# On-chip regrouping of the RNN and LSTM input products, parity-double-buffered y and xl tiles, a loop unrolled by two, and a single-DMA x row load

A Trainium2 kernel in raw Bass, reviewed for correctness before it was run.

## The reference

~~~python
import numpy as np
import jax
import jax.numpy as jnp
def _softmax(x, axis=-1):
    return jax.nn.softmax(x, axis=axis)
def _gelu(x):
    return jax.nn.gelu(x, approximate=True)
def _silu(x):
    return jax.nn.silu(x)
def _sigmoid(x):
    return jax.nn.sigmoid(x)
def _layernorm(x, axis=-1, eps=1e-05):
    m = jnp.mean(x, axis=axis, keepdims=True)
    v = jnp.var(x, axis=axis, keepdims=True)
    return (x - m) / jnp.sqrt(v + eps)
def _scatter_add(tgt, idx, src, axis=0):
    return tgt.at[idx].add(src)
def _segment_sum(src, seg, n):
    return jax.ops.segment_sum(src, seg, n)
kernel_name = 'mk_cond_resid_d2_seqx_r2_a05498'
def setup_inputs(seed: int=0):
    np.random.seed(seed)
    _w = jnp.asarray
    def _rec_inputs():
        import jax
        import jax.numpy as jnp
        _rk = jax.random.key(seed)
        x = -0.000125 + 0.9999 * jax.random.normal(jax.random.fold_in(_rk, 1), (32, 128, 512), jnp.float32)
        _lenS = 128 - jax.random.randint(jax.random.fold_in(_rk, 7), (32,), 0, max(1, 128 // 4) + 1, jnp.int32)
        _lenS2 = 128 - jax.random.randint(jax.random.fold_in(_rk, 8), (32,), 0, max(1, 128 // 4) + 1, jnp.int32)
        cond_1024 = -0.00493535 + 1.00056 * jax.random.normal(jax.random.fold_in(_rk, 11), (32, 512), jnp.float32)
        return (x, cond_1024)
    x, cond_1024 = _rec_inputs()
    def _L0_cond_setup():
        import jax, jax.numpy as jnp
        import numpy as np
        N, T, D, H = (64, 256, 512, 512)
        key = jax.random.key(seed)
        k1, k2, k3, k4 = jax.random.split(key, 4)
        x = jax.random.normal(k1, (N, T, D), dtype=jnp.float32)
        h0 = jax.random.normal(k2, (N, H), dtype=jnp.float32)
        Wx = jax.random.normal(k3, (D, H), dtype=jnp.float32) / np.sqrt(D)
        Wh = jax.random.normal(k4, (H, H), dtype=jnp.float32) / np.sqrt(H)
        b = jnp.zeros((H,), dtype=jnp.float32)
        return {'x': x, 'h0': h0, 'Wx': Wx, 'Wh': Wh, 'b': b}
    _L0_cond_all = _L0_cond_setup()
    _L0_cond_in = {k: v for k, v in _L0_cond_all.items() if k in ('Wx', 'Wh', 'b')}
    del _L0_cond_all
    def _L1_cond_setup():
        import jax, jax.numpy as jnp
        import numpy as np
        import math
        N, T, D, H = (64, 256, 512, 512)
        key = jax.random.key(seed)
        k1, k2, k3, k4 = jax.random.split(key, 4)
        x = jax.random.normal(k1, (N, T, D), dtype=jnp.float32)
        h0 = jax.random.normal(k2, (N, H), dtype=jnp.float32)
        Wx = jax.random.normal(k3, (D, 4 * H), dtype=jnp.float32) / math.sqrt(D)
        Wh = jax.random.normal(k4, (H, 4 * H), dtype=jnp.float32) / math.sqrt(H)
        b = jnp.zeros((4 * H,), dtype=jnp.float32)
        return {'x': x, 'h0': h0, 'Wx': Wx, 'Wh': Wh, 'b': b}
    _L1_cond_all = _L1_cond_setup()
    _L1_cond_in = {k: v for k, v in _L1_cond_all.items() if k in ('Wx', 'Wh', 'b')}
    del _L1_cond_all
    return {'x': x, 'cond_1024': cond_1024, 'L0_cond_Wx': _L0_cond_in['Wx'], 'L0_cond_Wh': _L0_cond_in['Wh'], 'L0_cond_b': _L0_cond_in['b'], 'L1_cond_Wx': _L1_cond_in['Wx'], 'L1_cond_Wh': _L1_cond_in['Wh'], 'L1_cond_b': _L1_cond_in['b']}
def reference(x, cond_1024, L0_cond_Wx, L0_cond_Wh, L0_cond_b, L1_cond_Wx, L1_cond_Wh, L1_cond_b):
    import jax
    import jax.numpy as jnp
    def _L0_cond_ref(x, h0, Wx, Wh, b):
        import jax, jax.numpy as jnp
        import numpy as np
        N, T, D, H = (64, 256, 512, 512)
        xW = jnp.einsum('ntd,dh->nth', x, Wx) + b
        xW_t = jnp.swapaxes(xW, 0, 1)
        def step(prev_h, xw):
            next_h = jnp.tanh(prev_h @ Wh + xw)
            return (next_h, next_h)
        _, h_t = jax.lax.scan(step, h0, xW_t)
        return jnp.swapaxes(h_t, 0, 1)
    def _L1_cond_ref(x, h0, Wx, Wh, b):
        import jax, jax.numpy as jnp
        import numpy as np
        import math
        N, T, D, H = (64, 256, 512, 512)
        Hdim = h0.shape[1]
        xW = jnp.einsum('ntd,dg->ntg', x, Wx) + b
        def step(carry, xw_t):
            prev_h, prev_c = carry
            a = xw_t + prev_h @ Wh
            i = jax.nn.sigmoid(a[:, :Hdim])
            f = jax.nn.sigmoid(a[:, Hdim:2 * Hdim])
            o = jax.nn.sigmoid(a[:, 2 * Hdim:3 * Hdim])
            g = jnp.tanh(a[:, 3 * Hdim:])
            next_c = f * prev_c + i * g
            next_h = o * jnp.tanh(next_c)
            return ((next_h, next_c), next_h)
        c0 = jnp.zeros_like(h0)
        _, hs = jax.lax.scan(step, (h0, c0), jnp.swapaxes(xW, 0, 1))
        return jnp.swapaxes(hs, 0, 1)
    x = x + _L0_cond_ref(x, cond_1024, L0_cond_Wx, L0_cond_Wh, L0_cond_b)
    x = x + _L1_cond_ref(x, cond_1024, L1_cond_Wx, L1_cond_Wh, L1_cond_b)
    return x
_drawn_inputs = setup_inputs
def setup_inputs(seed=0):
    import zlib
    import numpy as np
    out = dict(_drawn_inputs(seed))
    spreads = {'L0_cond_b': (0.0, 0.1), 'L1_cond_b': (0.0, 0.295)}
    factors = {}
    for name, (base, spread) in spreads.items():
        noise = np.random.default_rng([zlib.crc32(name.encode()), seed]).standard_normal(out[name].shape)
        drawn = base * np.exp(spread * noise) if base else spread * noise
        out[name] = jnp.asarray(drawn.astype(out[name].dtype))
    for name, factor in factors.items():
        out[name] = (out[name] * factor).astype(out[name].dtype)
    return out
~~~

## The kernel before

This version passed the check below.

~~~python
from contextlib import ExitStack
import concourse.bass as bass
from concourse import mybir
ALU = mybir.AluOpType
ACT = mybir.ActivationFunctionType
F32 = mybir.dt.float32
F32R = mybir.dt.float32r
P = 128
TG = 4
STAGES = 5
DMA = 16
def rnn_lstm_kernel(nc, x, h0, WxR, WhR, bR, WxL, WhL, bL, out):
    B, T, D = x.shape
    H = WhR.shape[0]
    J = H // P
    G = WhL.shape[1] // H
    GU = G * P
    NG = T // TG
    assert D == H and B * J == P and TG * B == P and J == TG and GU == 512
    ctx = ExitStack()
    with ctx:
        def sb(name, shape, dt=F32):
            return ctx.enter_context(nc.sbuf_tensor(name, shape, dt))
        def bank(name):
            return ctx.enter_context(nc.psum_tensor(name, [P, 512], F32))
        def sem(name):
            return ctx.enter_context(nc.semaphore(name))
        wxl_hi = sb("wxl_hi", [P, J, G * H], F32R)
        wxl_lo = sb("wxl_lo", [P, J, G * H], F32R)
        whl = sb("whl", [P, J, G * H])
        wxr_hi = sb("wxr_hi", [P, J, H], F32R)
        wxr_lo = sb("wxr_lo", [P, J, H], F32R)
        whr = sb("whr", [P, J, H])
        bias_l = sb("bias_l", [P, J, G, P])
        bias_r = sb("bias_r", [P, H])
        ident = sb("ident", [P, P])
        x_rows = sb("x_rows", [P, D])
        xT_hi = sb("xT_hi", [P, J, P], F32R)
        xT_lo = sb("xT_lo", [P, J, P], F32R)
        xT = sb("xT", [P, J, TG, B])
        yT = sb("yT", [P, J, TG, B])
        yT_hi = sb("yT_hi", [P, J, P], F32R)
        yT_lo = sb("yT_lo", [P, J, P], F32R)
        xr_rows = sb("xr_rows", [P, H])
        xr_sliced = sb("xr_sliced", [P, TG, P])
        xl_rows = sb("xl_rows", [P, J, GU])
        xl_sliced = sb("xl_sliced", [P, TG, GU])
        x_sliced = sb("x_sliced", [P, TG, P])
        y_new = sb("y_new", [P, TG, P])
        y_mid = sb("y_mid", [P, TG, P])
        y_old = sb("y_old", [P, TG, P])
        result = sb("result", [P, TG, P])
        h0_sliced = sb("h0_sliced", [P, P])
        pre_r = sb("pre_r", [P, P])
        h_r = sb("h_r", [P, P])
        hT_r = sb("hT_r", [P, J, B])
        pre_l = sb("pre_l", [P, GU])
        gates = sb("gates", [P, GU])
        fc = sb("fc", [P, P])
        ig = sb("ig", [P, P])
        c = sb("c", [P, P])
        tanh_c = sb("tanh_c", [P, P])
        h_l = sb("h_l", [P, P])
        hT_l = sb("hT_l", [P, J, B])
        stage = [xl_rows, xl_sliced]
        ps_l = bank("ps_l")
        ps_r = bank("ps_r")
        ps_tr = bank("ps_tr")
        ps_tl = bank("ps_tl")
        ps_xt = bank("ps_xt")
        ps_xr = bank("ps_xr")
        ps_xl = [bank("ps_xl0"), bank("ps_xl1")]
        s_h0 = sem("h0_loaded")
        s_wxr = sem("wxr_loaded")
        s_whr = sem("whr_loaded")
        s_wxl = [sem("wxl_loaded0"), sem("wxl_loaded1")]
        s_whl = sem("whl_loaded")
        s_bias_r = sem("bias_r_loaded")
        s_bias_l = sem("bias_l_loaded")
        s_ident0 = sem("ident_zeroed")
        s_ident = sem("ident_ready")
        s_c0 = sem("c_zeroed")
        w_hi = sem("weights_high")
        w_split = sem("weights_split")
        x_rows_in = sem("x_rows_in")
        x_sliced_in = sem("x_sliced_in")
        x_T = sem("x_transposed")
        xT_high = sem("xT_high")
        xT_split = sem("xT_split")
        xT_whole = sem("xT_whole")
        xr_mm = sem("xr_product")
        xr_out = sem("xr_evacuated")
        xr_moved = sem("xr_moved")
        rnn_mm = sem("rnn_product")
        rnn_pre = sem("rnn_preactivation")
        rnn_h = sem("rnn_h")
        rnn_T = sem("rnn_h_transposed")
        rnn_hT = sem("rnn_hT")
        y_done = sem("y_step")
        yT_done = sem("yT_step")
        yT_high = sem("yT_high")
        yT_split = sem("yT_split")
        y_mid_ready = sem("y_new_to_mid")
        y_shift = sem("y_mid_to_old")
        xl_mm = sem("xl_product")
        xl_out = sem("xl_evacuated")
        xl_moved = sem("xl_moved")
        lstm_mm = sem("lstm_product")
        lstm_pre = sem("lstm_preactivation")
        lstm_act = sem("lstm_activation")
        lstm_fc = sem("lstm_products_of_c")
        lstm_c = sem("lstm_c")
        lstm_h = sem("lstm_h")
        lstm_T = sem("lstm_h_transposed")
        lstm_hT = sem("lstm_hT")
        out_done = sem("out_step")
        stored = sem("out_stored")
        FIRST_FULL, LAST_FULL = STAGES, NG - 2
        def schedule(eng, step):
            for n in range(FIRST_FULL):
                step(n, n)
            with eng.Fori(FIRST_FULL, LAST_FULL + 1) as n:
                step(n, FIRST_FULL)
            for n in range(LAST_FULL + 1, NG + STAGES - 1):
                step(n, n)
        def works(at, stage_of):
            return 0 <= at - stage_of < NG
        def wait(eng, s, value):
            if not (isinstance(value, int) and value <= 0):
                eng.wait_ge(s, value)
        def sliced_dram(t, first):
            v = t.rearrange("b t (j u) -> j b t u", j=J)
            return [v[j, :, bass.ds(first, TG), :] for j in range(J)]
        block = ctx.enter_context(nc.Block())
        @block.sync
        def _(sp):
            def load_x_rows(group):
                for t in range(TG):
                    src = x.rearrange("b t d -> t b d")[bass.ds(group * TG + t, 1), :, :]
                    sp.dma_start(x_rows[t * B:(t + 1) * B, :], src.rearrange("t b d -> (t b) d")).then_inc(x_rows_in, DMA)
            def load_x_sliced(group):
                for j, src in enumerate(sliced_dram(x, group * TG)):
                    sp.dma_start(x_sliced[j * B:(j + 1) * B, :, :], src).then_inc(x_sliced_in, DMA)
            def load_wxl(k):
                sp.dma_start(stage[(k + 1) % 2][:, :, :].rearrange("p a n -> p (a n)"),
                             WxL[k * P:(k + 1) * P, :]).then_inc(s_wxl[k % 2], DMA)
            def store(group):
                sp.wait_ge(out_done, TG * (group + 1))
                for j, dst in enumerate(sliced_dram(out, group * TG)):
                    sp.dma_start(dst, result[j * B:(j + 1) * B, :, :]).then_inc(stored, DMA)
            def shift_old(n):
                sp.wait_ge(y_mid_ready, DMA * (n - 2))
                sp.dma_start(y_old[:, :, :], y_mid[:, :, :]).then_inc(y_shift, DMA)
            load_x_rows(0)
            for j in range(J):
                sp.dma_start(h0_sliced[j * B:(j + 1) * B, :], h0[:, j * P:(j + 1) * P]).then_inc(s_h0, DMA)
            sp.dma_start(stage[0][:, :, :], WxR.rearrange("(k p) n -> p k n", p=P)).then_inc(s_wxr, DMA)
            sp.dma_start(whr[:, :, :], WhR.rearrange("(k p) n -> p k n", p=P)).then_inc(s_whr, DMA)
            sp.dma_start(bias_r[:, :], bass.AP(tensor=bR.tensor, offset=0, ap=[[0, P], [1, H]])).then_inc(s_bias_r, DMA)
            for j in range(J):
                sp.dma_start(bias_l[:, j, :, :], bass.AP(tensor=bL.tensor, offset=j * P, ap=[[0, P], [H, G], [1, P]])
                             ).then_inc(s_bias_l, DMA)
            load_wxl(0)
            sp.wait_ge(w_split, 1)
            load_wxl(1)
            sp.dma_start(whl[:, :, :], WhL.rearrange("(k p) n -> p k n", p=P)).then_inc(s_whl, DMA)
            def body(n, at):
                if at == 2:
                    for k in (2, 3):
                        sp.wait_ge(w_split, k)
                        load_wxl(k)
                if works(at, 1):
                    wait(sp, y_done, (n - 1) * TG)
                    load_x_sliced(n - 1)
                if works(at, 3):
                    for j in range(J):
                        if j == 0 and works(at, 4):
                            sp.wait_ge(lstm_pre, 2 * TG * (n - 3))
                        if j == J - 1:
                            if works(at, 4):
                                store(n - 4)
                            shift_old(n)
                        sp.wait_ge(xl_out, J * (n - 3) + j + 1)
                        for t in range(TG):
                            sp.dma_start(xl_sliced[j * B:(j + 1) * B, t, :], xl_rows[t * B:(t + 1) * B, j, :]
                                         ).then_inc(xl_moved, DMA)
                elif works(at, 4):
                    store(n - 4)
                if works(at, 2):
                    if works(at, 3):
                        sp.wait_ge(y_shift, DMA * (n - 2))
                    sp.wait_ge(y_done, TG * (n - 1))
                    sp.dma_start(y_mid[:, :, :], y_new[:, :, :]).then_inc(y_mid_ready, DMA)
                if works(at + 1, 0):
                    sp.wait_ge(x_T, J * (n + 1))
                    load_x_rows(n + 1)
                if works(at, 1):
                    if works(at, 2):
                        sp.wait_ge(rnn_pre, TG * (n - 1))
                    sp.wait_ge(xr_out, n)
                    for t in range(TG):
                        for j in range(J):
                            sp.dma_start(xr_sliced[j * B:(j + 1) * B, t, :],
                                         xr_rows[t * B:(t + 1) * B, j * P:(j + 1) * P]).then_inc(xr_moved, DMA)
            schedule(sp, body)
            sp.wait_ge(stored, DMA * J * NG)
        def per_step(step):
            def body(n, at):
                for t in range(TG):
                    step(n, at, t)
            return body
        @block.gpsimd
        def _(pool):
            nc.gpsimd.memset(ident[:, :], 0.0).then_inc(s_ident0, 1)
            pool.wait_ge(s_ident0, 1)
            nc.gpsimd.affine_select(out=ident[:, :], in_=ident[:, :], compare_op=ALU.not_equal, fill=1.0, base=0,
                                    pattern=[[-1, P]], channel_multiplier=1).then_inc(s_ident, 1)
            def step(n, at, t):
                if works(at, 4):
                    s = (n - 4) * TG + t
                    if t == 0:
                        wait(pool, stored, DMA * J * (n - 4))
                        pool.wait_ge(y_shift, DMA * (n - 3))
                    pool.wait_ge(lstm_h, s + 1)
                    nc.gpsimd.tensor_tensor(result[:, t, :], y_old[:, t, :], h_l[:, :], ALU.add).then_inc(out_done, 1)
                if works(at, 2):
                    s = (n - 2) * TG + t
                    if t == 0:
                        pool.wait_ge(x_sliced_in, DMA * J * (n - 1))
                        wait(pool, y_mid_ready, DMA * (n - 2))
                    pool.wait_ge(rnn_h, s + 1)
                    nc.gpsimd.tensor_tensor(y_new[:, t, :], x_sliced[:, t, :], h_r[:, :], ALU.add).then_inc(y_done, 1)
                    if t == 0:
                        pool.wait_ge(xT_whole, n - 1)
                        wait(pool, yT_split, n - 2)
                    pool.wait_ge(rnn_hT, s + 2)
                    nc.gpsimd.tensor_tensor(yT[:, :, t, :], xT[:, :, t, :], hT_r[:, :, :], ALU.add).then_inc(yT_done, 1)
                if t == TG - 1:
                    if works(at, 1):
                        pool.wait_ge(xT_split, n)
                        if works(at, 2):
                            pool.wait_ge(yT_done, (n - 1) * TG)
                        nc.gpsimd.tensor_tensor(xT[:, :, :, :].rearrange("p k t b -> p (k t b)"),
                                                xT_hi[:, :, :].bitcast(F32).rearrange("p k m -> p (k m)"),
                                                xT_lo[:, :, :].bitcast(F32).rearrange("p k m -> p (k m)"),
                                                ALU.add).then_inc(xT_whole, 1)
            schedule(pool, per_step(step))
        @block.scalar
        def _(act):
            def split_high(loaded, value, src, dst):
                act.wait_ge(loaded, value)
                nc.scalar.activation(dst, src, ACT.Copy).then_inc(w_hi, 1)
            split_high(s_wxr, DMA, stage[0][:, :, :], wxr_hi[:, :, :])
            act.wait_ge(rnn_T, 1)
            nc.scalar.activation(hT_r[:, :, :].rearrange("p k b -> p (k b)"), ps_tr[:, 0:P], ACT.Copy).then_inc(rnn_hT, 1)
            def step(n, at, t):
                if works(at, 4):
                    s = (n - 4) * TG + t
                    act.wait_ge(lstm_pre, 2 * s + 1)
                    nc.scalar.activation(gates[:, 0:2 * P], pre_l[:, 0:2 * P], ACT.Sigmoid).then_inc(lstm_act, 1)
                    act.wait_ge(lstm_pre, 2 * s + 2)
                    nc.scalar.activation(gates[:, 3 * P:GU], pre_l[:, 3 * P:GU], ACT.Tanh).then_inc(lstm_act, 1)
                    nc.scalar.activation(gates[:, 2 * P:3 * P], pre_l[:, 2 * P:3 * P], ACT.Sigmoid).then_inc(lstm_act, 1)
                    act.wait_ge(lstm_c, s + 1)
                    nc.scalar.activation(tanh_c[:, :], c[:, :], ACT.Tanh).then_inc(lstm_act, 1)
                if works(at, 2):
                    s = (n - 2) * TG + t
                    act.wait_ge(rnn_pre, s + 1)
                    wait(act, y_done, s)
                    nc.scalar.activation(h_r[:, :], pre_r[:, :], ACT.Tanh).then_inc(rnn_h, 1)
                    act.wait_ge(rnn_T, s + 2)
                    wait(act, yT_done, s)
                    nc.scalar.activation(hT_r[:, :, :].rearrange("p k b -> p (k b)"), ps_tr[:, 0:P],
                                         ACT.Copy).then_inc(rnn_hT, 1)
                if at == 2:
                    split_high(s_wxl[t % 2], DMA * (t // 2 + 1), stage[(t + 1) % 2][:, :, :].rearrange("p a n -> p (a n)"),
                               wxl_hi[:, t, :])
                if t == TG - 1:
                    if works(at, 2):
                        act.wait_ge(yT_done, (n - 1) * TG)
                        if works(at, 3):
                            act.wait_ge(xl_mm, (n - 2) * J)
                        nc.scalar.activation(yT_hi[:, :, :].rearrange("p k m -> p (k m)"),
                                             yT[:, :, :, :].rearrange("p k t b -> p (k t b)"), ACT.Copy).then_inc(yT_high, 1)
                    if works(at, 0):
                        act.wait_ge(x_T, (n + 1) * J)
                        if works(at, 1):
                            act.wait_ge(xr_mm, n)
                            act.wait_ge(xT_whole, n)
                        nc.scalar.activation(xT_hi[:, :, :].rearrange("p k m -> p (k m)"), ps_xt[:, :],
                                             ACT.Copy).then_inc(xT_high, 1)
            schedule(act, per_step(step))
        @block.vector
        def _(dve):
            nc.vector.memset(c[:, :], 0.0).then_inc(s_c0, 1)
            def split_low(src, high, dst):
                return nc.vector.tensor_tensor(dst, src, high.bitcast(F32), ALU.subtract)
            dve.wait_ge(w_hi, 1)
            split_low(stage[0][:, :, :], wxr_hi[:, :, :], wxr_lo[:, :, :]).then_inc(w_split, 1)
            dve.wait_ge(rnn_hT, 1)
            nc.vector.tensor_copy(hT_l[:, :, :], hT_r[:, :, :]).then_inc(lstm_hT, 1)
            dve.wait_ge(s_bias_r, DMA)
            dve.wait_ge(s_bias_l, DMA * J)
            def step(n, at, t):
                if works(at, 4):
                    s = (n - 4) * TG + t
                    if at == 4 and t == 0:
                        dve.wait_ge(s_c0, 1)
                    if t == 0:
                        dve.wait_ge(xl_moved, DMA * J * TG * (n - 3))
                    dve.wait_ge(lstm_mm, s + 1)
                    for half in (0, 1):
                        cols = slice(half * 2 * P, (half + 1) * 2 * P)
                        nc.vector.tensor_tensor(pre_l[:, cols], ps_l[:, cols], xl_sliced[:, t, cols],
                                                ALU.add).then_inc(lstm_pre, 1)
                    dve.wait_ge(lstm_act, 4 * s + 1)
                    nc.vector.tensor_tensor(fc[:, :], gates[:, P:2 * P], c[:, :], ALU.mult).then_inc(lstm_fc, 1)
                    dve.wait_ge(lstm_act, 4 * s + 2)
                    nc.vector.tensor_tensor(ig[:, :], gates[:, 0:P], gates[:, 3 * P:GU], ALU.mult).then_inc(lstm_fc, 1)
                    dve.wait_ge(lstm_fc, 2 * s + 2)
                    nc.vector.tensor_tensor(c[:, :], fc[:, :], ig[:, :], ALU.add).then_inc(lstm_c, 1)
                if works(at, 2):
                    s = (n - 2) * TG + t
                    if t == 0:
                        dve.wait_ge(xr_moved, DMA * J * TG * (n - 1))
                    dve.wait_ge(rnn_mm, s + 1)
                    nc.vector.tensor_tensor(pre_r[:, :], ps_r[:, 0:P], xr_sliced[:, t, :], ALU.add).then_inc(rnn_pre, 1)
                if works(at, 4):
                    s = (n - 4) * TG + t
                    dve.wait_ge(lstm_act, 4 * s + 4)
                    wait(dve, out_done, s)
                    nc.vector.tensor_tensor(h_l[:, :], gates[:, 2 * P:3 * P], tanh_c[:, :], ALU.mult).then_inc(lstm_h, 1)
                    dve.wait_ge(lstm_T, s + 1)
                    nc.vector.tensor_copy(hT_l[:, :, :].rearrange("p k b -> p (k b)"), ps_tl[:, 0:P]).then_inc(lstm_hT, 1)
                if works(at, 3):
                    dve.wait_ge(xl_mm, (n - 3) * J + t + 1)
                    nc.vector.tensor_tensor(xl_rows[:, t, :], ps_xl[t % 2][:, :],
                                            bias_l[:, t, :, :].rearrange("p g u -> p (g u)"), ALU.add).then_inc(xl_out, 1)
                if at == 2:
                    dve.wait_ge(w_hi, t + 2)
                    split_low(stage[(t + 1) % 2][:, :, :].rearrange("p a n -> p (a n)"), wxl_hi[:, t, :],
                              wxl_lo[:, t, :]).then_inc(w_split, 1)
                if t == TG - 1:
                    if works(at, 1):
                        dve.wait_ge(xr_mm, n)
                        nc.vector.tensor_tensor(xr_rows[:, :], ps_xr[:, :], bias_r[:, :], ALU.add).then_inc(xr_out, 1)
                    if works(at, 2):
                        dve.wait_ge(yT_high, n - 1)
                        split_low(yT[:, :, :, :].rearrange("p k t b -> p (k t b)"),
                                  yT_hi[:, :, :].rearrange("p k m -> p (k m)"),
                                  yT_lo[:, :, :].rearrange("p k m -> p (k m)")).then_inc(yT_split, 1)
                    if works(at, 0):
                        dve.wait_ge(xT_high, n + 1)
                        split_low(ps_xt[:, :], xT_hi[:, :, :].rearrange("p k m -> p (k m)"),
                                  xT_lo[:, :, :].rearrange("p k m -> p (k m)")).then_inc(xT_split, 1)
            schedule(dve, per_step(step))
        @block.tensor
        def _(pe):
            def recurrent(ps, hT, w, cols):
                for k in range(J):
                    for j in range(J):
                        last = nc.tensor.matmul(ps[j * B:(j + 1) * B, 0:cols], hT[:, k, :], w(k, j),
                                                start=(k == 0), stop=(k == J - 1))
                return last
            def whr_slice(k, j):
                return whr[:, k, j * P:(j + 1) * P]
            def whl_slice(k, j):
                return whl[:, k, :].rearrange("p (g j u) -> p j g u", j=J, u=P)[:, j, :, :]
            def wxl_slice(w, k, j):
                return w[:, k, :].rearrange("p (g j u) -> p j g u", j=J, u=P)[:, j, :, :]
            def input_product(ps, hi, lo, w_high, w_low, k):
                nc.tensor.matmul(ps[:, :], hi, w_high, start=(k == 0), stop=False)
                nc.tensor.matmul(ps[:, :], lo, w_high, start=False, stop=False)
                return nc.tensor.matmul(ps[:, :], hi, w_low, start=False, stop=(k == J - 1))
            pe.wait_ge(s_ident, 1)
            pe.wait_ge(s_h0, DMA * J)
            nc.tensor.transpose(ps_tr[:, 0:P], h0_sliced[:, :], ident[:, :]).then_inc(rnn_T, 1)
            def step(n, at, t):
                if works(at, 4):
                    s = (n - 4) * TG + t
                    if at == 4 and t == 0:
                        pe.wait_ge(s_whl, DMA)
                    pe.wait_ge(lstm_hT, s + 1)
                    recurrent(ps_l, hT_l, whl_slice, GU).then_inc(lstm_mm, 1)
                if works(at, 2):
                    s = (n - 2) * TG + t
                    if at == 2 and t == 0:
                        pe.wait_ge(s_whr, DMA)
                    pe.wait_ge(rnn_hT, s + 1)
                    recurrent(ps_r, hT_r, whr_slice, P).then_inc(rnn_mm, 1)
                if works(at, 3):
                    if at == 3 and t == 0:
                        pe.wait_ge(w_split, 1 + J)
                    if t == 0:
                        pe.wait_ge(yT_split, n - 2)
                    if at > 3 or t >= 2:
                        pe.wait_ge(xl_out, (n - 3) * J + t - 1)
                    for k in (0, 1):
                        input_product(ps_xl[t % 2], yT_hi[:, k, :], yT_lo[:, k, :],
                                      wxl_slice(wxl_hi, k, t), wxl_slice(wxl_lo, k, t), k)
                if works(at, 2):
                    pe.wait_ge(rnn_h, s + 1)
                    nc.tensor.transpose(ps_tr[:, 0:P], h_r[:, :], ident[:, :]).then_inc(rnn_T, 1)
                if works(at, 3):
                    for k in (2, 3):
                        last = input_product(ps_xl[t % 2], yT_hi[:, k, :], yT_lo[:, k, :],
                                             wxl_slice(wxl_hi, k, t), wxl_slice(wxl_lo, k, t), k)
                    last.then_inc(xl_mm, 1)
                if works(at, 4):
                    pe.wait_ge(lstm_h, (n - 4) * TG + t + 1)
                    nc.tensor.transpose(ps_tl[:, 0:P], h_l[:, :], ident[:, :]).then_inc(lstm_T, 1)
                if works(at, 1):
                    if at == 1 and t == 0:
                        pe.wait_ge(w_split, 1)
                    if t == 0:
                        pe.wait_ge(xT_split, n)
                        wait(pe, xr_out, n - 1)
                    last = input_product(ps_xr, xT_hi[:, t, :], xT_lo[:, t, :], wxr_hi[:, t, :], wxr_lo[:, t, :], t)
                    if t == TG - 1:
                        last.then_inc(xr_mm, 1)
                if works(at, 0):
                    if t == 0:
                        pe.wait_ge(x_rows_in, DMA * TG * (n + 1))
                        wait(pe, xT_split, n)
                    nc.tensor.transpose(ps_xt[:, t * P:(t + 1) * P], x_rows[:, t * P:(t + 1) * P], ident[:, :]
                                        ).then_inc(x_T, 1)
            schedule(pe, per_step(step))
_INS = ["x", "cond_1024", "L0_cond_Wx", "L0_cond_Wh", "L0_cond_b", "L1_cond_Wx", "L1_cond_Wh", "L1_cond_b"]
def kernel(**inputs):
    import numpy as np
    import concourse.bacc as bacc
    from concourse.bass_utils import run_bass_kernel_spmd
    nc = bacc.Bacc("TRN2", target_bir_lowering=False, num_devices=1)
    arrays, args = {}, []
    for name in _INS:
        a = np.ascontiguousarray(inputs[name])
        arrays[f"in_{name}"] = a
        args.append(nc.dram_tensor(f"in_{name}", a.shape, mybir.dt.from_np(a.dtype), kind="ExternalInput").ap())
    shape = inputs["x"].shape
    out = nc.dram_tensor("out_0", shape, F32, kind="ExternalOutput").ap()
    rnn_lstm_kernel(nc, *args, out)
    r = run_bass_kernel_spmd(nc, [arrays], core_ids=[0])
    return r.results[0]["out_0"]
~~~

## The change

The change removes the SBUF-to-SBUF DMAs that regrouped the input products from (time, batch) rows to (hidden-slice, batch) rows. VectorE and GpSimd now write their results straight into the target 32-partition block. The y_new/y_mid/y_old chain becomes two buffers chosen by step parity, and xl_sliced also gets two, so the steady loop is unrolled by two to keep the parity static. ScalarE takes over evacuating the RNN product bank, and the x rows of a group arrive in one DMA instead of four.

~~~diff
--- before.py
+++ after.py
@@ -42,14 +42,11 @@
         yT_hi = sb("yT_hi", [P, J, P], F32R)
         yT_lo = sb("yT_lo", [P, J, P], F32R)
         xr_rows = sb("xr_rows", [P, H])
         xr_sliced = sb("xr_sliced", [P, TG, P])
-        xl_rows = sb("xl_rows", [P, J, GU])
-        xl_sliced = sb("xl_sliced", [P, TG, GU])
+        xl_sliced = [sb("xl_sliced0", [P, TG, GU]), sb("xl_sliced1", [P, TG, GU])]
         x_sliced = sb("x_sliced", [P, TG, P])
-        y_new = sb("y_new", [P, TG, P])
-        y_mid = sb("y_mid", [P, TG, P])
-        y_old = sb("y_old", [P, TG, P])
+        y_sliced = [sb("y_sliced0", [P, TG, P]), sb("y_sliced1", [P, TG, P])]
         result = sb("result", [P, TG, P])
         h0_sliced = sb("h0_sliced", [P, P])
         pre_r = sb("pre_r", [P, P])
         h_r = sb("h_r", [P, P])
@@ -61,9 +58,9 @@
         c = sb("c", [P, P])
         tanh_c = sb("tanh_c", [P, P])
         h_l = sb("h_l", [P, P])
         hT_l = sb("hT_l", [P, J, B])
-        stage = [xl_rows, xl_sliced]
+        stage = xl_sliced
         ps_l = bank("ps_l")
         ps_r = bank("ps_r")
         ps_tr = bank("ps_tr")
         ps_tl = bank("ps_tl")
@@ -99,13 +96,10 @@
         y_done = sem("y_step")
         yT_done = sem("yT_step")
         yT_high = sem("yT_high")
         yT_split = sem("yT_split")
-        y_mid_ready = sem("y_new_to_mid")
-        y_shift = sem("y_mid_to_old")
         xl_mm = sem("xl_product")
         xl_out = sem("xl_evacuated")
-        xl_moved = sem("xl_moved")
         lstm_mm = sem("lstm_product")
         lstm_pre = sem("lstm_preactivation")
         lstm_act = sem("lstm_activation")
         lstm_fc = sem("lstm_products_of_c")
@@ -118,10 +112,12 @@
         FIRST_FULL, LAST_FULL = STAGES, NG - 2
         def schedule(eng, step):
             for n in range(FIRST_FULL):
                 step(n, n)
-            with eng.Fori(FIRST_FULL, LAST_FULL + 1) as n:
+            assert (LAST_FULL + 1 - FIRST_FULL) % 2 == 0
+            with eng.Fori(FIRST_FULL, LAST_FULL, 2) as n:
                 step(n, FIRST_FULL)
+                step(n + 1, FIRST_FULL + 1)
             for n in range(LAST_FULL + 1, NG + STAGES - 1):
                 step(n, n)
         def works(at, stage_of):
             return 0 <= at - stage_of < NG
@@ -134,11 +130,10 @@
         block = ctx.enter_context(nc.Block())
         @block.sync
         def _(sp):
             def load_x_rows(group):
-                for t in range(TG):
-                    src = x.rearrange("b t d -> t b d")[bass.ds(group * TG + t, 1), :, :]
-                    sp.dma_start(x_rows[t * B:(t + 1) * B, :], src.rearrange("t b d -> (t b) d")).then_inc(x_rows_in, DMA)
+                src = x[:, bass.ds(group * TG, TG), :].rearrange("b t d -> t b d")
+                sp.dma_start(x_rows[:, :], src).then_inc(x_rows_in, DMA)
             def load_x_sliced(group):
                 for j, src in enumerate(sliced_dram(x, group * TG)):
                     sp.dma_start(x_sliced[j * B:(j + 1) * B, :, :], src).then_inc(x_sliced_in, DMA)
             def load_wxl(k):
@@ -147,11 +142,8 @@
             def store(group):
                 sp.wait_ge(out_done, TG * (group + 1))
                 for j, dst in enumerate(sliced_dram(out, group * TG)):
                     sp.dma_start(dst, result[j * B:(j + 1) * B, :, :]).then_inc(stored, DMA)
-            def shift_old(n):
-                sp.wait_ge(y_mid_ready, DMA * (n - 2))
-                sp.dma_start(y_old[:, :, :], y_mid[:, :, :]).then_inc(y_shift, DMA)
             load_x_rows(0)
             for j in range(J):
                 sp.dma_start(h0_sliced[j * B:(j + 1) * B, :], h0[:, j * P:(j + 1) * P]).then_inc(s_h0, DMA)
             sp.dma_start(stage[0][:, :, :], WxR.rearrange("(k p) n -> p k n", p=P)).then_inc(s_wxr, DMA)
@@ -171,38 +163,13 @@
                         load_wxl(k)
                 if works(at, 1):
                     wait(sp, y_done, (n - 1) * TG)
                     load_x_sliced(n - 1)
-                if works(at, 3):
-                    for j in range(J):
-                        if j == 0 and works(at, 4):
-                            sp.wait_ge(lstm_pre, 2 * TG * (n - 3))
-                        if j == J - 1:
-                            if works(at, 4):
-                                store(n - 4)
-                            shift_old(n)
-                        sp.wait_ge(xl_out, J * (n - 3) + j + 1)
-                        for t in range(TG):
-                            sp.dma_start(xl_sliced[j * B:(j + 1) * B, t, :], xl_rows[t * B:(t + 1) * B, j, :]
-                                         ).then_inc(xl_moved, DMA)
-                elif works(at, 4):
+                if works(at, 4):
                     store(n - 4)
-                if works(at, 2):
-                    if works(at, 3):
-                        sp.wait_ge(y_shift, DMA * (n - 2))
-                    sp.wait_ge(y_done, TG * (n - 1))
-                    sp.dma_start(y_mid[:, :, :], y_new[:, :, :]).then_inc(y_mid_ready, DMA)
                 if works(at + 1, 0):
                     sp.wait_ge(x_T, J * (n + 1))
                     load_x_rows(n + 1)
-                if works(at, 1):
-                    if works(at, 2):
-                        sp.wait_ge(rnn_pre, TG * (n - 1))
-                    sp.wait_ge(xr_out, n)
-                    for t in range(TG):
-                        for j in range(J):
-                            sp.dma_start(xr_sliced[j * B:(j + 1) * B, t, :],
-                                         xr_rows[t * B:(t + 1) * B, j * P:(j + 1) * P]).then_inc(xr_moved, DMA)
             schedule(sp, body)
             sp.wait_ge(stored, DMA * J * NG)
         def per_step(step):
             def body(n, at):
@@ -214,23 +181,24 @@
             nc.gpsimd.memset(ident[:, :], 0.0).then_inc(s_ident0, 1)
             pool.wait_ge(s_ident0, 1)
             nc.gpsimd.affine_select(out=ident[:, :], in_=ident[:, :], compare_op=ALU.not_equal, fill=1.0, base=0,
                                     pattern=[[-1, P]], channel_multiplier=1).then_inc(s_ident, 1)
+            pool.wait_ge(s_bias_r, DMA)
             def step(n, at, t):
                 if works(at, 4):
                     s = (n - 4) * TG + t
                     if t == 0:
                         wait(pool, stored, DMA * J * (n - 4))
-                        pool.wait_ge(y_shift, DMA * (n - 3))
                     pool.wait_ge(lstm_h, s + 1)
-                    nc.gpsimd.tensor_tensor(result[:, t, :], y_old[:, t, :], h_l[:, :], ALU.add).then_inc(out_done, 1)
+                    nc.gpsimd.tensor_tensor(result[:, t, :], y_sliced[at % 2][:, t, :], h_l[:, :], ALU.add).then_inc(out_done, 1)
                 if works(at, 2):
                     s = (n - 2) * TG + t
                     if t == 0:
                         pool.wait_ge(x_sliced_in, DMA * J * (n - 1))
-                        wait(pool, y_mid_ready, DMA * (n - 2))
+                    if works(at, 4):
+                        pool.wait_ge(out_done, (n - 4) * TG + t + 1)
                     pool.wait_ge(rnn_h, s + 1)
-                    nc.gpsimd.tensor_tensor(y_new[:, t, :], x_sliced[:, t, :], h_r[:, :], ALU.add).then_inc(y_done, 1)
+                    nc.gpsimd.tensor_tensor(y_sliced[at % 2][:, t, :], x_sliced[:, t, :], h_r[:, :], ALU.add).then_inc(y_done, 1)
                     if t == 0:
                         pool.wait_ge(xT_whole, n - 1)
                         wait(pool, yT_split, n - 2)
                     pool.wait_ge(rnn_hT, s + 2)
@@ -243,8 +211,16 @@
                         nc.gpsimd.tensor_tensor(xT[:, :, :, :].rearrange("p k t b -> p (k t b)"),
                                                 xT_hi[:, :, :].bitcast(F32).rearrange("p k m -> p (k m)"),
                                                 xT_lo[:, :, :].bitcast(F32).rearrange("p k m -> p (k m)"),
                                                 ALU.add).then_inc(xT_whole, 1)
+                        pool.wait_ge(xr_out, n)
+                        if works(at, 2):
+                            pool.wait_ge(rnn_pre, (n - 1) * TG)
+                        for q in range(TG):
+                            for j in range(J):
+                                rows, cols = slice(q * B, (q + 1) * B), slice(j * P, (j + 1) * P)
+                                nc.gpsimd.tensor_tensor(xr_sliced[j * B:(j + 1) * B, q, :], xr_rows[rows, cols],
+                                                        bias_r[rows, cols], ALU.add).then_inc(xr_moved, 1)
             schedule(pool, per_step(step))
         @block.scalar
         def _(act):
             def split_high(loaded, value, src, dst):
@@ -275,8 +251,12 @@
                 if at == 2:
                     split_high(s_wxl[t % 2], DMA * (t // 2 + 1), stage[(t + 1) % 2][:, :, :].rearrange("p a n -> p (a n)"),
                                wxl_hi[:, t, :])
                 if t == TG - 1:
+                    if works(at, 1):
+                        act.wait_ge(xr_mm, n)
+                        wait(act, xr_moved, J * TG * (n - 1))
+                        nc.scalar.activation(xr_rows[:, :], ps_xr[:, :], ACT.Copy).then_inc(xr_out, 1)
                     if works(at, 2):
                         act.wait_ge(yT_done, (n - 1) * TG)
                         if works(at, 3):
                             act.wait_ge(xl_mm, (n - 2) * J)
@@ -284,9 +264,8 @@
                                              yT[:, :, :, :].rearrange("p k t b -> p (k t b)"), ACT.Copy).then_inc(yT_high, 1)
                     if works(at, 0):
                         act.wait_ge(x_T, (n + 1) * J)
                         if works(at, 1):
-                            act.wait_ge(xr_mm, n)
                             act.wait_ge(xT_whole, n)
                         nc.scalar.activation(xT_hi[:, :, :].rearrange("p k m -> p (k m)"), ps_xt[:, :],
                                              ACT.Copy).then_inc(xT_high, 1)
             schedule(act, per_step(step))
@@ -298,21 +277,20 @@
             dve.wait_ge(w_hi, 1)
             split_low(stage[0][:, :, :], wxr_hi[:, :, :], wxr_lo[:, :, :]).then_inc(w_split, 1)
             dve.wait_ge(rnn_hT, 1)
             nc.vector.tensor_copy(hT_l[:, :, :], hT_r[:, :, :]).then_inc(lstm_hT, 1)
-            dve.wait_ge(s_bias_r, DMA)
             dve.wait_ge(s_bias_l, DMA * J)
             def step(n, at, t):
                 if works(at, 4):
                     s = (n - 4) * TG + t
                     if at == 4 and t == 0:
                         dve.wait_ge(s_c0, 1)
                     if t == 0:
-                        dve.wait_ge(xl_moved, DMA * J * TG * (n - 3))
+                        dve.wait_ge(xl_out, J * (n - 3))
                     dve.wait_ge(lstm_mm, s + 1)
                     for half in (0, 1):
                         cols = slice(half * 2 * P, (half + 1) * 2 * P)
-                        nc.vector.tensor_tensor(pre_l[:, cols], ps_l[:, cols], xl_sliced[:, t, cols],
+                        nc.vector.tensor_tensor(pre_l[:, cols], ps_l[:, cols], xl_sliced[at % 2][:, t, cols],
                                                 ALU.add).then_inc(lstm_pre, 1)
                     dve.wait_ge(lstm_act, 4 * s + 1)
                     nc.vector.tensor_tensor(fc[:, :], gates[:, P:2 * P], c[:, :], ALU.mult).then_inc(lstm_fc, 1)
                     dve.wait_ge(lstm_act, 4 * s + 2)
@@ -321,9 +299,9 @@
                     nc.vector.tensor_tensor(c[:, :], fc[:, :], ig[:, :], ALU.add).then_inc(lstm_c, 1)
                 if works(at, 2):
                     s = (n - 2) * TG + t
                     if t == 0:
-                        dve.wait_ge(xr_moved, DMA * J * TG * (n - 1))
+                        dve.wait_ge(xr_moved, J * TG * (n - 1))
                     dve.wait_ge(rnn_mm, s + 1)
                     nc.vector.tensor_tensor(pre_r[:, :], ps_r[:, 0:P], xr_sliced[:, t, :], ALU.add).then_inc(rnn_pre, 1)
                 if works(at, 4):
                     s = (n - 4) * TG + t
@@ -333,18 +311,19 @@
                     dve.wait_ge(lstm_T, s + 1)
                     nc.vector.tensor_copy(hT_l[:, :, :].rearrange("p k b -> p (k b)"), ps_tl[:, 0:P]).then_inc(lstm_hT, 1)
                 if works(at, 3):
                     dve.wait_ge(xl_mm, (n - 3) * J + t + 1)
-                    nc.vector.tensor_tensor(xl_rows[:, t, :], ps_xl[t % 2][:, :],
-                                            bias_l[:, t, :, :].rearrange("p g u -> p (g u)"), ALU.add).then_inc(xl_out, 1)
+                    for q in range(TG):
+                        rows = slice(q * B, (q + 1) * B)
+                        done = nc.vector.tensor_tensor(
+                            xl_sliced[(at - 3) % 2][t * B:(t + 1) * B, q, :], ps_xl[t % 2][rows, :],
+                            bias_l[rows, t, :, :].rearrange("p g u -> p (g u)"), ALU.add)
+                    done.then_inc(xl_out, 1)
                 if at == 2:
                     dve.wait_ge(w_hi, t + 2)
                     split_low(stage[(t + 1) % 2][:, :, :].rearrange("p a n -> p (a n)"), wxl_hi[:, t, :],
                               wxl_lo[:, t, :]).then_inc(w_split, 1)
                 if t == TG - 1:
-                    if works(at, 1):
-                        dve.wait_ge(xr_mm, n)
-                        nc.vector.tensor_tensor(xr_rows[:, :], ps_xr[:, :], bias_r[:, :], ALU.add).then_inc(xr_out, 1)
                     if works(at, 2):
                         dve.wait_ge(yT_high, n - 1)
                         split_low(yT[:, :, :, :].rearrange("p k t b -> p (k t b)"),
                                   yT_hi[:, :, :].rearrange("p k m -> p (k m)"),
@@ -419,9 +398,9 @@
                     if t == TG - 1:
                         last.then_inc(xr_mm, 1)
                 if works(at, 0):
                     if t == 0:
-                        pe.wait_ge(x_rows_in, DMA * TG * (n + 1))
+                        pe.wait_ge(x_rows_in, DMA * (n + 1))
                         wait(pe, xT_split, n)
                     nc.tensor.transpose(ps_xt[:, t * P:(t + 1) * P], x_rows[:, t * P:(t + 1) * P], ident[:, :]
                                         ).then_inc(x_T, 1)
             schedule(pe, per_step(step))
~~~

## The check

The check is the build for the chip, then a run in the instruction-level simulator with its race detector on. The run must end, and the outputs must be finite and agree with the reference within bounds. The ways it can end:

A. it passes
B. a data race: two accesses to the same memory (SBUF, PSUM or DRAM) that nothing orders, a PSUM bank conflict among them
C. a semaphore race: a wait that different increments can meet, or an increment or clear that is not ordered with a wait and can change what the wait sees
D. deadlock or hang: instructions wait on each other for ever, whether the build finds the cycle, the simulator stops, or the run times out
E. NaN or inf turns up in an output or on the way
F. wrong values: finite, but they differ from the reference by more than the check allows
G. a read of memory that was never written or still holds another tile's data, or an access out of bounds
H. the build refuses the kernel: no space, an operand or instruction that the hardware rules do not allow, or a check of the builder such as low-precision accumulation
I. the chip stops the program with an error

## The review, before the run

Sizes: B=32, T=128, TG=J=4, NG=32, so FIRST_FULL=5 and LAST_FULL=30.

**Loop.** `Fori(FIRST_FULL, LAST_FULL, 2)` gives n=5,7,…,29, and each trip also runs n+1, covering 5..30. `at` is 5 then 6, so `at % 2` equals n % 2 in prologue, loop and tail. Every `works` test holds at 6. The largest `load_x_rows` group in the loop is 31, which is in range.

**xl_sliced.** Group n-3 is written to `(at - 3) % 2` in step n and read from `at % 2` in step n+1, the same buffer.
- RAW on VectorE: `dve.wait_ge(xl_out, J * (n - 3))` equals the count after step n-1.
- WAR: the overwrite comes one step after the reads. By then VectorE has waited on `lstm_act`, which ScalarE raises only after `lstm_pre`.
- `xl_out` sits on the last of four writes. The first three, and their reads of `ps_xl`, rely on in-order completion on VectorE. PE's wait `(n - 3) * J + t - 1` still matches one increment per t.
- As weight staging: the last staged read of buffer 0 precedes `w_split`=5. PE waits for that before the first `xl_mm`, and VectorE's first write follows `xl_mm`.

**y_sliced.** Group g is written in step g+2 and read in step g+4, the same parity. The same-step overwrite is guarded by `pool.wait_ge(out_done, (n - 4) * TG + t + 1)`. RAW is ordered through ScalarE's `wait(act, y_done, s)`, then `rnn_h`, then GpSimd. Only the final y write (`y_done`=128) has no direct waiter. The later `yT_done`=128 reaches GpSimd through `yT_high`, `yT_split`, PE and `lstm_h`, which again needs in-order completion.

**xr path.**
- ScalarE copies `ps_xr` after `xr_mm` n and after `xr_moved` 16(n-1), so xr_rows is free.
- GpSimd raises `xr_moved` 16 times per group, and VectorE waits `J * TG * (n - 1)`. The last values are 512 and 512.
- The xr_sliced overwrite waits on `rnn_pre` (n-1)·4, which is the last read of group n-2.
- PE waits on `xr_out` n-1 before reusing the bank.
- The `xr_mm` wait that protects xT_hi now stands earlier in the same ScalarE step.
- bias_r is covered by `pool.wait_ge(s_bias_r, DMA)`.

**Deadlock.** In step n, t=3, PE reaches `xr_mm` needing only earlier ScalarE and VectorE work. ScalarE then raises `xr_out`. GpSimd has already issued its yT, out_done and xT_whole work before waiting on `xr_out`. SP's waits on `y_done` and `out_done` precede that point, and its wait on `x_T` does not depend on `xr_out` n. No cycle was found. In step 2 the reloads still wait on `w_split` 2 and 3.

**Layouts and operands.** `xl_sliced[t*B+b, q]` takes `ps_xl[q*B+b]` for slice t, and xr_sliced takes `xr_rows[q*B+b, j*P+u]`. Both equal the old DMAs. The xl op has one PSUM and one SBUF input. The GpSimd op has two SBUF inputs on the same partitions. The output starts in another 32-partition quadrant, which moves data between partitions. The Trainium skill's "VectorE: DVE Perf Modes" limits only the start partitions of SBUF inputs. GpSimd shifting its output is less documented.

**x_rows.** `sp.dma_start(x_rows[:, :], src)` pairs a [128, 512] destination with a [4, 32, 512] source. Element order agrees (t, b, d), and keeping the SBUF side two-dimensional avoids stepping partitions in a later dimension. The skill's "DMA: Bandwidth & Descriptors" takes each side's slowest dimension separately, so unequal splits are meaningful. Every DMA in the old kernel had equal shapes, so a builder shape check would stop here. Counts agree: 16 per load against `DMA * (n + 1)`.

**Numerics and space.** The ScalarE Copy from PSUM is fp32 to fp32, and the bias add stays fp32. SBUF use falls by one [P, TG, P] tile.

Least trusted: the unequal shapes in `load_x_rows`. Next is the single `xl_out` increment for four VectorE writes.

A 64%, B 11%, C 2%, D 3%, E 1%, F 3%, G 1%, H 14%, I 1%.

Forecast: A

## The result

The version failed with a data race.

~~~text
RaceCondition: Serialization hazard (Pool instruction with Q7 core 2 writing SBUF partitions 32-47 then Pool instruction with Q7 core 0 writing SBUF partitions 32-47): the earlier instruction is Pool instruction #8 and engine Pool is only synchronized with Pool instructions through #7 when the current instruction issues; two Q7 cores both reading, or both writing, the same 16 SBUF partitions at the same time can corrupt data and hang the Pool engine (seen on trn2 hardware). Make the Pool engine wait for the earlier instruction's completion before it issues the current one.
Earlier instruction:
I-280 :  PL TensorTensor wait:S[xT_split]>=1 out=[dt.float32@xT_set:[[512, 128], [1, 512]]] in=[dt.float32@xT_hi_set:[[512, 128], [1, 512]], dt.float32@xT_lo_set:[[512, 128], [1, 512]]] op=AluOpType.add  update:S[xT_whole]++1
Current instruction:
I-283 :  PL TensorTensor out=[dt.float32@xr_sliced_set+16384:[[512, 32], [1, 128]]] in=[dt.float32@xr_rows_set+128:[[512, 32], [1, 128]], dt.float32@bias_r_set+128:[[512, 32], [1, 128]]] op=AluOpType.add  update:S[xr_moved]++1
~~~

## The repair

A later version passed the same check. Against the failing version:

~~~diff
--- before.py
+++ after.py
@@ -41,7 +41,6 @@
         yT = sb("yT", [P, J, TG, B])
         yT_hi = sb("yT_hi", [P, J, P], F32R)
         yT_lo = sb("yT_lo", [P, J, P], F32R)
-        xr_rows = sb("xr_rows", [P, H])
         xr_sliced = sb("xr_sliced", [P, TG, P])
         xl_sliced = [sb("xl_sliced0", [P, TG, GU]), sb("xl_sliced1", [P, TG, GU])]
         x_sliced = sb("x_sliced", [P, TG, P])
@@ -87,7 +86,6 @@
         xT_whole = sem("xT_whole")
         xr_mm = sem("xr_product")
         xr_out = sem("xr_evacuated")
-        xr_moved = sem("xr_moved")
         rnn_mm = sem("rnn_product")
         rnn_pre = sem("rnn_preactivation")
         rnn_h = sem("rnn_h")
@@ -182,7 +180,6 @@
             pool.wait_ge(s_ident0, 1)
             nc.gpsimd.affine_select(out=ident[:, :], in_=ident[:, :], compare_op=ALU.not_equal, fill=1.0, base=0,
                                     pattern=[[-1, P]], channel_multiplier=1).then_inc(s_ident, 1)
-            pool.wait_ge(s_bias_r, DMA)
             def step(n, at, t):
                 if works(at, 4):
                     s = (n - 4) * TG + t
@@ -212,14 +209,6 @@
                                                 xT_hi[:, :, :].bitcast(F32).rearrange("p k m -> p (k m)"),
                                                 xT_lo[:, :, :].bitcast(F32).rearrange("p k m -> p (k m)"),
                                                 ALU.add).then_inc(xT_whole, 1)
-                        pool.wait_ge(xr_out, n)
-                        if works(at, 2):
-                            pool.wait_ge(rnn_pre, (n - 1) * TG)
-                        for q in range(TG):
-                            for j in range(J):
-                                rows, cols = slice(q * B, (q + 1) * B), slice(j * P, (j + 1) * P)
-                                nc.gpsimd.tensor_tensor(xr_sliced[j * B:(j + 1) * B, q, :], xr_rows[rows, cols],
-                                                        bias_r[rows, cols], ALU.add).then_inc(xr_moved, 1)
             schedule(pool, per_step(step))
         @block.scalar
         def _(act):
@@ -252,10 +241,6 @@
                     split_high(s_wxl[t % 2], DMA * (t // 2 + 1), stage[(t + 1) % 2][:, :, :].rearrange("p a n -> p (a n)"),
                                wxl_hi[:, t, :])
                 if t == TG - 1:
-                    if works(at, 1):
-                        act.wait_ge(xr_mm, n)
-                        wait(act, xr_moved, J * TG * (n - 1))
-                        nc.scalar.activation(xr_rows[:, :], ps_xr[:, :], ACT.Copy).then_inc(xr_out, 1)
                     if works(at, 2):
                         act.wait_ge(yT_done, (n - 1) * TG)
                         if works(at, 3):
@@ -278,6 +263,7 @@
             split_low(stage[0][:, :, :], wxr_hi[:, :, :], wxr_lo[:, :, :]).then_inc(w_split, 1)
             dve.wait_ge(rnn_hT, 1)
             nc.vector.tensor_copy(hT_l[:, :, :], hT_r[:, :, :]).then_inc(lstm_hT, 1)
+            dve.wait_ge(s_bias_r, DMA)
             dve.wait_ge(s_bias_l, DMA * J)
             def step(n, at, t):
                 if works(at, 4):
@@ -300,7 +286,7 @@
                 if works(at, 2):
                     s = (n - 2) * TG + t
                     if t == 0:
-                        dve.wait_ge(xr_moved, J * TG * (n - 1))
+                        dve.wait_ge(xr_out, n - 1)
                     dve.wait_ge(rnn_mm, s + 1)
                     nc.vector.tensor_tensor(pre_r[:, :], ps_r[:, 0:P], xr_sliced[:, t, :], ALU.add).then_inc(rnn_pre, 1)
                 if works(at, 4):
@@ -323,6 +309,14 @@
                     split_low(stage[(t + 1) % 2][:, :, :].rearrange("p a n -> p (a n)"), wxl_hi[:, t, :],
                               wxl_lo[:, t, :]).then_inc(w_split, 1)
                 if t == TG - 1:
+                    if works(at, 1):
+                        dve.wait_ge(xr_mm, n)
+                        for q in range(TG):
+                            for j in range(J):
+                                rows, cols = slice(q * B, (q + 1) * B), slice(j * P, (j + 1) * P)
+                                done = nc.vector.tensor_tensor(xr_sliced[j * B:(j + 1) * B, q, :], ps_xr[rows, cols],
+                                                               bias_r[rows, cols], ALU.add)
+                        done.then_inc(xr_out, 1)
                     if works(at, 2):
                         dve.wait_ge(yT_high, n - 1)
                         split_low(yT[:, :, :, :].rearrange("p k t b -> p (k t b)"),
~~~

## Which parts matter

Each of these was run through the same check:

- the repair without its part at lines 44 to 44 (from `xr_rows = sb("xr_rows", [P, H])`) of the failing version: passed the check
- the repair without its part at lines 90 to 90 (from `xr_moved = sem("xr_moved")`) of the failing version: passed the check
- the repair without its part at lines 281 to 281 (from `dve.wait_ge(s_bias_l, DMA * J)`) of the failing version: passed the check
- only the part of the repair at lines 185 to 222 (from `pool.wait_ge(s_bias_r, DMA)`) of the failing version: deadlocked ("DeadlockException: Deadlock detected! / simulate(): machine quiescent with 11 timeline(s) still parked — deadlock: /   core 0 I-1249: parked on SemWait { wait: SyncWait { sync_type: semaphore, id: 121, ant_name: Some("xr_moved"), wait_mode: sem_ge_imm, wait_value: Some(16), wait_reg: None }, receive_overhead_ns: 11 }")
- only the part of the repair at lines 255 to 258 (from `if works(at, 1):`) of the failing version: deadlocked ("DeadlockException: Deadlock detected! / simulate(): machine quiescent with 22 timeline(s) still parked — deadlock: /   core 0 I-1366: parked on SemWait { wait: SyncWait { sync_type: semaphore, id: 121, ant_name: Some("xr_moved"), wait_mode: sem_ge_imm, wait_value: Some(16), wait_reg: None }, receive_overhead_ns: 11 }")
- only the part of the repair at lines 303 to 326 (from `dve.wait_ge(xr_moved, J * TG * (n - 1))`) of the failing version: failed with a data race ("PsumBankConflict: PSUM bank conflict (core 0): Activation READ(ps_xr) and the earlier DVE READ(ps_xr) both use PSUM bank 5, partitions 0-31, and nothing orders them: the earlier instruction is DVE instruction #8 and engine Activation is only synchronized with DVE instructions through #4. Two engines may not access one 2048-byte PSUM bank within the same 32-partition quadrant at the same time, reads included and whether or not their bytes overlap (here partitions 0-31 on DVE and 0-127 on Activation): the bank is one single-ported RAM per partition and the")

## Why

The fault is the new GpSimd loop:

`nc.gpsimd.tensor_tensor(xr_sliced[j * B:(j + 1) * B, q, :], xr_rows[rows, cols],`

It reads partitions `q * B` onward and writes partitions `j * B` onward. Whenever `q != j`, the output lies in another 32-partition block than the inputs. That holds for 12 of the 16 instructions per group.

The tool names the first bad pair.
- **Earlier:** I-280 waits `S[xT_split]>=1`. Since the code waits for `n`, this is step n=1, the first `xT_whole` add. It covers 128 partitions, and its core 2 writes partitions 32-47.
- **Current:** I-283 has `xr_sliced_set+16384` as output, and 16384 / 512 = 32, so it starts at partition 32. Its inputs carry the offset +128, which is partition 0, column 128. That is q=0, j=1.

The message says core 0 writes partitions 32-47 here. So core 0 serves the first 16 partitions of this output, which starts at partition 32, and core 2 wrote those partitions just before. The q=0, j=0 instruction is not reported, because its operands start at partition 0, like the add's, and each core stays on its own partitions.

The two instructions share no bytes: one writes `xT`, the other `xr_sliced`. The hazard is two Q7 cores writing one group of 16 partitions at the same time.

Nothing orders them. The only wait between the two is `pool.wait_ge(xr_out, n)`; the `rnn_pre` wait needs `works(at, 2)`, which is false at step 1. ScalarE raises `xr_out` after `xr_mm` and, from step 2 on, after an older `xr_moved`. Its own `act.wait_ge(xT_whole, n)` comes later in the step. So `xr_out` says nothing about completion of the same step's `xT_whole` add. Hence "only synchronized with Pool instructions through #7", when the earlier instruction is #8.

The loop has further pairs of the same form with the add. For example, q=0, j=2 has core 0 writing partitions 64-79, which core 4 writes in the add, with no wait on the add's completion between. A single wait on `xT_whole` before the loop would thus order the add against the loop, the reported pair included (not run).

The repair deletes the GpSimd loop, and with it every GpSimd write into a foreign block. The GpSimd instructions left in the steps use all 128 partitions for inputs and output. VectorE now adds `ps_xr` and `bias_r` straight into `xr_sliced` and raises `xr_out` once per group. This cures the fault rather than hiding it, since the cross-core writes no longer exist.

Three parts belong together, as the single-part runs show.
- Deleting only the GpSimd loop and its waits removes the only increments of `xr_moved`. VectorE waits for 16 at step 2, t=0, and the run deadlocks there. ScalarE has a wait for 16 at step 2, t=3, but cannot reach it: at step 2, t=0 it waits on `rnn_pre`, which VectorE would raise only after its own wait. So I-1249 should be VectorE's wait, though the message does not name the engine.
- Deleting only ScalarE's evacuation removes the only increment of `xr_out`. GpSimd stops at its step 1 wait before the loop, so `xr_moved` again never reaches 16.
- Adding only the VectorE evacuation, with VectorE's wait changed to `xr_out`, leaves ScalarE reading `ps_xr` too, and the tool reports a PSUM bank conflict between the two reads.

Removing `xr_rows` and `xr_moved` is cleanup: the repair passed without either part. It also passed without `dve.wait_ge(s_bias_r, DMA)`. After the repair no other line waits on `s_bias_r`. The runs do not show what made the checker accept its absence, so that pass is no proof that the wait is idle.

## On a chip

Yes, by the tool's message: two Q7 cores both writing the same 16 partitions at once can corrupt data and hang the Pool engine, which it says was seen on trn2 hardware. The Trainium skill's "GPSIMD Engine Reference" supports the missing order, since a core starts the next Pool instruction as soon as its own share of the last is done; it describes stale reads rather than this write clash. No chip run is shown.

## The review in hindsight

The review chose A and gave B 11%. It touched the place: "GpSimd shifting its output is less documented." It then moved on and called the `x_rows` shapes least trusted. The repair keeps that load and passed.

The step that went wrong is the operand check. The only rule it cited there is a VectorE rule about input start partitions; for the GpSimd instruction it noted thin documentation and did not follow up where the output lies. It also wrote "GpSimd has already issued its yT, out_done and xT_whole work before waiting on `xr_out`". That is enough for the deadlock argument it served, but issued is not completed, and eight cores finish separately, so it gives no order between the `xT_whole` add and the loop.

Its list for the xr path checked bytes, counts and buffer reuse, all of which hold. It did not ask which core writes which partitions. Writing out q=0, j=1 would have shown inputs on partitions 0-31 and output on 32-63, shortly after a 128-partition add, with no wait on that add's completion in between.

Its reading of the VectorE regrouping into `xl_sliced`, with one `xl_out` increment for four writes, held in the check: the repair keeps it and passes.

## What to carry to other kernels

When a partition-shifting operation moves onto GpSimd, map each instruction's input and output partitions to 16-partition groups and find which Q7 core reads and which writes each group. Two Pool instructions in which different cores both write, or both read, the same group need a wait on the earlier one's completion, even if they touch different tensors; so does one that reads what a different core wrote in the earlier one. A wait on another engine's semaphore helps only if the awaited increment depends on the completion of the earlier Pool instruction. When such work moves to another engine, move the evacuation, its increments and every wait together: in the runs above, partial moves deadlocked or raised a PSUM bank conflict.
